# A change to a kernel

A Trainium2 kernel in raw Bass. Each change is traced through the code before it is run; then its result is given, and at the end why.

## The inputs

From the reference program:

~~~python
kernel_name = 'mk_metaformer_d2_conv_nchw256_r2_0f2673'
~~~

The reference program's inputs, by name, type and shape:

~~~text
x: float32 [2, 128, 48, 48]
L0_conv_qkv_w: float32 [384]
L0_conv_qkv_b: float32 [384]
L0_conv_out_w: float32 [128, 128]
L0_conv_pos_table: float32 [225, 8]
L0_ffn_router_w: float32 [8, 128]
L0_ffn_w1: float32 [8, 128, 128]
L0_ffn_b1: float32 [8, 128]
L0_ffn_w2: float32 [8, 128, 128]
L0_ffn_b2: float32 [8, 128]
L1_conv_W1: float32 [1, 1, 9, 1, 1]
L1_conv_W2: float32 [32, 1, 9, 9]
L1_conv_conv1_w: float32 [32, 128]
L1_conv_conv1_b: float32 [32]
L1_conv_conv2_w: float32 [128, 32]
L1_conv_conv2_b: float32 [128]
L1_conv_gn1_g: float32 [32]
L1_conv_gn1_b: float32 [32]
L1_conv_gnm_g: float32 [32]
L1_conv_gnm_b: float32 [32]
L1_conv_gn2_g: float32 [128]
L1_conv_gn2_b: float32 [128]
L1_ffn_gate_w: float32 [128, 16]
L1_ffn_gate_b: float32 [16]
L1_ffn_w1: float32 [16, 128, 256]
L1_ffn_w2: float32 [16, 128, 256]
L1_ffn_w3: float32 [16, 256, 128]
~~~

## The kernel

This version passes the check below. Parts that the changes do not touch are left out, as marked.

~~~python
import concourse.bass as bass
from concourse import mybir
from contextlib import ExitStack
def metaformer_program(nc, x_tok, params, consts, pos_bias, out_wT, conv1_wT, conv2_wT, w2_rows, w1_conv,
                       router_wT, gate_wT, gate_b, moe0_w1, moe0_w2, moe0_b1, moe0_b2, moe1_w12, moe1_w3, out):
    fp32 = mybir.dt.float32
    i32 = mybir.dt.int32
    ALU = mybir.AluOpType
    ACT = mybir.ActivationFunctionType
    AX = mybir.AxisListType.X
    ds = bass.ds
    P = 128
    NB = 2
    IMG = 48
    NT = IMG * IMG
    TT = NT // P
    HEADS, HD, WS, WK = 8, 16, 4, 8
    NW = IMG // WS
    HW_ = NW // 2
    STEPS = 2 * NW
    Q = WS * WS
    KEYS = WK * WK
    GRID = NW + 1
    GROW = GRID * Q
    TG = 3
    NG = TT // TG
    EX = (8, 16)
    RING = 4
    GW = 1
    BITS = 4
    J = -(-((2 * NT + (P - 1) * EX[1]) // P) // RING) * RING
# ... lines 32 to 34 left out
    DN = NB * NG * EX[0]
    DLAG, DRING = 4, 5
    ROWS = EX[0] * TG
# ... lines 38 to 43 left out
    with ctx:
        def sb(name, shape, dt=fp32):
            return ctx.enter_context(nc.sbuf_tensor(name, shape, dt))
        def S(name):
            if name not in names:
                names[name] = ctx.enter_context(nc.semaphore(name))
            return names[name]
        banks = [ctx.enter_context(nc.psum_tensor(f"bank{i}", [P, 512], fp32)) for i in range(8)]
        xs_dram = [nc.dram_tensor(f"sorted_x{b}", (J * P, P), fp32).ap() for b in range(NB)]
        ys_dram = [nc.dram_tensor(f"sorted_y{b}", (J * P, P), fp32).ap() for b in range(NB)]
        xv_dram = [nc.dram_tensor(f"windows{b}", (GRID * GROW, P), fp32).ap() for b in range(NB)]
        comb_dram = [nc.dram_tensor(f"combine{b}", (NG * ROWS, P), fp32).ap() for b in range(NB)]
        XT = [sb(f"residual{b}", [P, TT, P]) for b in range(NB)]
        TN = [sb(f"normed{b}", [P, TT, P]) for b in range(NB)]
        QY = [sb(f"qy{b}", [P, NT]) for b in range(NB)]
        big = sb("padded_or_w12", [P, EX[1] * 512 + 4 * RING * P])
        KG = [big[:, b * GRID * GROW:(b + 1) * GRID * GROW].rearrange("p (y n) -> p y n", n=GROW) for b in range(NB)]
# ... lines 61 to 65 left out
        W12 = big[:, 0:EX[1] * 512].rearrange("p (e h) -> p e h", h=512)
# ... lines 67 to 72 left out
        CM = [sb(f"chan_major{b}", [P, NT]) for b in range(NB)]
# ... lines 74 to 86 left out
        CON = sb("consts", [P, 5 * P + HEADS // 2 + 2 + 32 + 7 * 32 + EMAX + J + TT + RING])
        IDN, TRI, ONE, G2, G8 = (CON[:, k * P:(k + 1) * P] for k in range(5))
# ... lines 89 to 95 left out
        (QW, QB, KW, KB, VW, VB, C1B, N1G, N1B, NMG, NMB, C2B, N2G, N2B) = (PRM[:, k:k + 1] for k in range(14))
# ... lines 97 to 106 left out
        RW = [sb("router_w", [P, EX[0]]), sb("gate_w", [P, EX[1]])]
        GB = sb("gate_b", [P, EX[1]])
        MXS = sb("score_max", [P, 2, HW_])
# ... lines 110 to 116 stand in the diff
        RV4 = sb("route_packed", [P, J // RING])
        EJ = sb("expert_cmp", [P, EMAX * J // 2])
        EPK = [sb(f"experts_of_tiles{b}", [P, WORDS], i32) for b in range(NB)]
        COMB = sb("combine", [P, NG, EX[0], TG])
        POS = [sb(f"slot{b}", [P, 2, TT], i32) for b in range(NB)]
        GATE = [sb(f"gate{b}", [P, 2, TT]) for b in range(NB)]
# ... lines 123 to 133 left out
        CMS = carve(1, 2 * P)[0]
        o = EX[1] * 512
        HB = [big[:, o + k * DG:o + (k + 1) * DG] for k in range(DRING)]
        XG, YG = ([big[:, o + (2 * k + h) * RING * P:o + (2 * k + h + 1) * RING * P].rearrange("p (r c) -> p r c", c=P)
                   for h in range(2)] for k in range(2))
        XS, YS = ([g[h][:, r, :] for h in range(2) for r in range(RING)] for g in (XG, YG))
# ... lines 140 to 144 left out
        def attend(step, n):
            def at(k):
                b, s = divmod(n - k, STEPS)
                return (n - k, b, s // 2) if 0 <= b < NB else None
            step(n % 2, at)
# ... lines 150 to 205 stand in the diff
            eng.wait_ge(S("t_full"), n + 1)
        def t_wait_read(eng, n):
            eng.wait_ge(S(f"t_read{t_banks[n]}"), t_turn[n] + 1)
# ... lines 209 to 214 stand in the diff
                t_wait_read(eng, max(n for n in last if t_banks[n] == k))
        def t_read(ins, n):
# ... lines 217 to 223 stand in the diff
            for k, a in enumerate(srcs):
                ins = nc.tensor.transpose(t_bank(n)[:, k * P:(k + 1) * P], a, IDN)
            ins.then_inc(S("t_full"), 1)
# ... lines 227 to 233 stand in the diff
        def through_buffer(h):
            return (J // RING + 1 - h) // 2
        def ys_free(eng, b, j, r, h):
            if r == 0 and (not isinstance(j, int) or b or j // RING >= 2):
                eng.wait_ge(S(f"ys_out{h}"), (j - RING * h) * (16 // (2 * RING)) + 16 * b * through_buffer(h))
        def gather_part(t):
            return t // TG if t < TT - 1 else NG
        def run(**phases):
            for name, *where in order:
                if name in phases:
                    phases[name](*where)
        def tile_groups(eng, b, step, lag, experts=True):
            E = EX[1]
# ... lines 247 to 275 left out
        def _(sp):
# ... lines 277 to 283 left out
            for dst, src in ((C1W, conv1_wT), (C2W, conv2_wT), (W1C, w1_conv), (RW[0], router_wT), (RW[1], gate_wT), (GB, gate_b)):
                sp.dma_start(dst[:, :], src).then_inc(S("small_in"), 16)
            sp.dma_start(W2R[:, :, :], w2_rows).then_inc(S("small_in"), 16)
# ... lines 287 to 289 left out
            sp.dma_start(B2D[:, :], moe0_b2).then_inc(S("moe0_in"), 16)
            sp.dma_start(W3[:, :, :, :], moe1_w3).then_inc(S("moe1_in"), 16)
# ... lines 292 to 320 stand in the diff
                    src = grid(b)[row + yb][hf:hf + NW].rearrange("(n w x) q c -> w (x q) n c", w=2, x=2)
                    for wl in range(2):
                        p0 = KEYS * wl + 2 * Q * yb
                        sp.dma_start(VT[n % 4][p0:p0 + 2 * Q], src[wl]).then_inc(S(f"v_in{n % 4}"), 16)
            def zero_fill(b):
                v = xs_dram[b].rearrange("(n r p) c -> n p r c", p=P, r=RING)
# ... lines 327 to 333 stand in the diff
                sp.dma_start(CMT[b][0:ROWS, :, :], comb_dram[b].rearrange("(g r) p -> r g p", r=ROWS)).then_inc(S(f"comb_rows{b}"), 16)
            def gates(k):
                b, q = divmod(k, 2 * NG)
                if k >= 3:
                    sp.wait_ge(S("gated"), 4 * (k - 2))
                rows = comb_dram[b][q * 4 * TG:(q + 1) * 4 * TG, :].rearrange("r p -> (r p)")
                sp.dma_start(GB_[k % 3].rearrange("p e n -> p (e n)"), rows.unsqueeze(0).broadcast_to([P, 4 * DG])).then_inc(S(f"gates{k % 3}"), 16)
            def moe(b):
# ... lines 342 to 364 left out
                for q in range(2 * turns, n):
                    if q + 2 < n:
                        load(q + 2, q % 2)
                    elif q == n - 1 and b == 0:
# ... lines 369 to 391 stand in the diff
            moe(0)
            moe(1)
            for b in range(NB):
                for g in range(NG):
                    sp.wait_ge(S("out_ready"), b * NG + g + 1)
                    sp.dma_start(out[b, :, g * TG:(g + 1) * TG, :], XT[b][:, g * TG:(g + 1) * TG, :]).then_inc(S("out_stored"), 16)
            sp.wait_ge(S("out_stored"), 16 * NB * NG)
        @block.gpsimd
        def _(pool):
# ... lines 401 to 440 left out
                nc.gpsimd.tensor_tensor(pn, pe_, RRC[:, hf, :].unsqueeze(2).broadcast_to([P, HW_, KEYS]), ALU.mult).then_inc(S("probs"), 1)
            def att(hf, at):
# ... lines 443 to 449 left out
                if at(-2):
                    queries(*at(-2))
# ... lines 452 to 458 stand in the diff
                    k = n // 4
                    pool.wait_ge(S("gelu"), n + 1)
                    if n % 4 == 0:
                        pool.wait_ge(S(f"gates{k % 3}"), 16 * (k // 3 + 1))
                    nc.gpsimd.tensor_tensor(HB[n % DRING], HB[n % DRING], GB_[k % 3][:, n % 4, :], ALU.mult).then_inc(S("gated"), 1)
            def pad(b):
                if b == 1:
                    pool.wait_ge(S("y_used"), DN)
# ... lines 467 to 488 left out
        def _(pe):
# ... lines 490 to 532 left out
            def att(hf, at):
# ... lines 534 to 539 left out
                if at(-1):
                    scores(*at(-1))
# ... lines 542 to 580 stand in the diff
                        pe.wait_ge(S("gelu"), n - 1)
                    nc.tensor.matmul(banks[HBANK[n % 2]][:, 0:DG], W1E[:, e, :], CM[b][:, g * DG:(g + 1) * DG],
                                     start=True, stop=True).then_inc(S("h_full"), 1)
                def ym(n):
                    gg, e = divmod(n, EX[0])
                    b, g = divmod(gg, NG)
                    acc = banks[YBANK[gg % 2]]
                    pe.wait_ge(S("gated"), n + 1)
# ... lines 589 to 594 stand in the diff
                    for t in range(TG):
                        ins = nc.tensor.matmul(acc[:, t * P:(t + 1) * P], HB[n % DRING][:, t * P:(t + 1) * P], W2E[:, e, :],
                                               start=False, stop=(e == EX[0] - 1 and t == TG - 1))
# ... lines 598 to 602 left out
            def route_b(b):
                E = EX[1]
                pe.wait_ge(S("chosen"), b + 1)
                nc.tensor.matmul(banks[6][:, 0:TT * E], TRI, RT[:, 5, 0:TT * E], start=True, stop=True)
# ... lines 607 to 613 stand in the diff
                def tx(j, r, h):
                    if r == 0:
# ... lines 616 to 618 left out
                    nc.tensor.transpose(banks[r % 2][:, 0:P], XS[h * RING + r], IDN).then_inc(S("x_transposed"), 1)
# ... lines 620 to 648 left out
            def group_stats(name, b):
# ... lines 650 to 653 left out
                nc.tensor.matmul(gn_cols((name, b)), mat, GVB[b][:, 0:2], start=True, stop=True).then_inc(S("gn_sum"), 1)
# ... lines 655 to 661 stand in the diff
                for hh in range(2):
# ... lines 663 to 665 left out
                ins.then_inc(S("conv1"), 1)
            def taps(b, first, last):
                if first == 0:
                    pe.wait_ge(S("hp_ready"), b + 1)
                    if b == 0:
                        pe.wait_ge(S("toeplitz"), 4)
                    else:
                        pe.wait_ge(S("y_read"), NB * NG)
                for m in range(first, last):
                    hh, n = divmod(m, KA * KX)
                    a, kx = divmod(n, KX)
                    ins = nc.tensor.matmul(banks[TAP[b][hh]][:, 0:HALF], TOEP[:, n, :],
                                           HP[b][:, hh * NW // 2 + a:hh * NW // 2 + a + NW // 2, kx:kx + IMG],
                                           start=(n == 0), stop=(n == KA * KX - 1))
                if last == 2 * KA * KX:
                    ins.then_inc(S("conv2"), 1)
            def conv2(b, n):
# ... lines 683 to 690 left out
                nc.tensor.matmul(banks[UP[b][n % k]][:, 0:HALF], C2W[32 * r:32 * r + 32, :], HC[b][32 * r:32 * r + 32, hh, :],
                                 start=True, stop=True).then_inc(S("up"), 1)
# ... lines 693 to 705 stand in the diff
                t_read(nc.scalar.activation(dst[:, g * TG * P:(g + 1) * TG * P], t_bank(n)[:, 0:TG * P], ACT.Copy), n)
            def lna(b, g):
                if b == 0 and g == 0:
                    act.wait_ge(S("q_scaled"), 1)
                n = group_no[("LNA", b, g)]
# ... lines 711 to 717 stand in the diff
                if n >= 2:
                    act.wait_ge(S("probs"), n - 1)
                nc.scalar.activation(PE_[hf], SB_[hf], ACT.Exp).then_inc(S("exps"), 1)
            def outs(n):
                hf = n % 2
                act.wait_ge(S("p_transposed"), n + 1)
# ... lines 724 to 731 left out
            def o_out(n, b, row):
# ... lines 733 to 738 left out
            def y_out(b, row):
                act.wait_ge(S("projected"), row + 1 + b * NW)
                nc.scalar.activation(QY[b][:, :].rearrange("p (r w h q) -> p r w h q", w=HW_, h=2, q=Q)[:, row].rearrange("p w h q -> p h w q"),
                                     banks[1][:, 0:NW * Q].rearrange("p (h w q) -> p h w q", h=2, q=Q), ACT.Copy).then_inc(S("attn_y"), 1)
            def att(hf, at):
# ... lines 744 to 748 left out
                    outs(at(3)[0])
# ... lines 750 to 756 stand in the diff
                    act.wait_ge(S("h_full"), n + 1)
# ... lines 758 to 760 left out
                    nc.scalar.activation(HB[n % DRING], banks[HBANK[n % 2]][:, 0:DG], ACT.Gelu, bias=B1C[:, e:e + 1]).then_inc(S("gelu"), 1)
            def moe(b):
# ... lines 763 to 792 left out
            def conv1(b):
# ... lines 794 to 810 left out
            def conv2(b, n):
# ... lines 812 to 814 left out
                nc.scalar.activation(cm[:, hh * NW * NW // 2:(hh + 1) * NW * NW // 2, r, :],
                                     banks[UP[b][n % len(UP[b])]][:, 0:HALF].rearrange("p (n x) -> p n x", x=WS),
                                     ACT.Identity, bias=C2B).then_inc(S("up_out"), 1)
            def conv_out(b, g):
                norm = gn_coef("XU", b)
                cols = slice(g * DG, (g + 1) * DG)
                nc.scalar.activation(QY[b][:, cols], CM[b][:, cols], ACT.Relu, **norm).then_inc(S("z3_ready"), 1)
            def route_a(l, b, g):
                if l == 1:
# ... lines 824 to 830 stand in the diff
            chain = [0]
            def link(ins):
                chain[0] += 1
                ins.then_inc(S("dve_chain"), 1)
                dve.wait_ge(S("dve_chain"), chain[0])
            tt, ts = nc.vector.tensor_tensor, nc.vector.tensor_scalar
            def tile_stats(b, g):
                for t in range(g * TG, (g + 1) * TG):
                    ins = nc.vector.bn_stats(STT[b][:, t, :], XT[b][:, t, :])
                if g == NG - 1:
# ... lines 841 to 865 stand in the diff
                ts(QS[:, 1:2], QB, HD ** -0.5, None, ALU.mult).then_inc(S("q_scaled"), 1)
                for a in range(2):
                    ins = ts(OWP[:, a, :], OWT[:, :], PAR[:, a:a + 1], None, ALU.mult)
                link(ins)
# ... lines 870 to 875 stand in the diff
                link(nc.vector.tensor_copy(right[:, NW, 0:NW], right[:, NW - 1, 0:NW, :, WS - 1:WS].broadcast_to([P, NW, WS, WS])))
                rows = KG[k].rearrange("p y (x a e) -> p y a x e", a=WS, e=WS)
                nc.vector.tensor_copy(rows[:, NW], rows[:, NW - 1, WS - 1:WS].broadcast_to([P, WS, GRID, WS])).then_inc(S("edge"), 1)
# ... lines 879 to 888 left out
            def sums(n):
# ... lines 890 to 895 left out
                nc.vector.reciprocal(RRC[:, hf, :], RSM[:, hf, :]).then_inc(S("rsum"), 1)
            def att(hf, at):
# ... lines 898 to 901 left out
            def add_group(m, b, g):
# ... lines 903 to 932 stand in the diff
                    link(nc.vector.tensor_reduce(v[2], row(0), AX, ALU.max))
# ... lines 934 to 960 stand in the diff
            def added(gg):
                b, g = divmod(gg, NG)
                if g == 0:
                    dve.wait_ge(S(f"normed_added{b}"), NG)
                dve.wait_ge(S("y_used"), EX[0] * (gg + 1))
                xt = XT[b][:, g * TG:(g + 1) * TG, :]
                tt(xt, xt, banks[YBANK[gg % 2]][:, 0:DG].rearrange("p (t c) -> p t c", c=P), ALU.add).then_inc(S("y_read"), 1)
                if g:
# ... lines 969 to 973 left out
            def slots(b):
                l, E = 1, EX[1]
                c = TT * E
                row, v, over_e, over_t = route_views(l)
# ... lines 978 to 1014 left out
            def moe(b):
# ... lines 1016 to 1020 left out
                def first(j, r):
# ... lines 1022 to 1024 left out
                    tt(HID[r][:, :], SG[r % 2][:, :], banks[2 + r % 2][:, 256:512], ALU.mult).then_inc(S("hid1"), 1)
                def step(j, r, h, expert, load):
# ... lines 1027 to 1029 left out
                    if ok(0):
                        weights(j, r, expert(0))
# ... lines 1032 to 1038 stand in the diff
                for g in range(NG):
                    for part in range(g, g + (2 if g == NG - 1 else 1)):
                        tiles = [t for t in range(g * TG, (g + 1) * TG) if gather_part(t) == part]
                        dve.wait_ge(S(f"gathered{part}"), 16 * 2 * len(tiles) * (b + 1))
                        for k in range(2):
                            for t in tiles:
                                ins = nc.vector.scalar_tensor_tensor(XT[b][:, t, :], G[k][:, t, :], GATE[b][:, k, t:t + 1], XT[b][:, t, :], ALU.mult, ALU.add)
# ... lines 1046 to 1068 left out
            def conv1(b):
# ... lines 1070 to 1075 left out
            def conv2(b):
                dve.wait_ge(S("z_ready"), b + 1)
                dve.wait_ge(S("up_out"), 8 * (b + 1))
                gn(("XU", b), [CM[b][:, k * NT // 6:(k + 1) * NT // 6] for k in range(6)], N2G, N2B)
            def conv_sum(b, g):
# ... lines 1081 to 1089 stand in the diff
    P, E, J, TT = 128, 16, 52, 18
    p = np.arange(P)
# ... lines 1092 to 1100 left out
def kernel(**inputs):
# ... lines 1102 to 1106 left out
    P = 128
# ... lines 1108 to 1114 left out
    index = ((qi - 4 * ky - ty + 7) * 15 + (qj - 4 * kx - tx + 7)).reshape(16, 64)
# ... lines 1116 to 1138 left out
    for name in arrays:
        arrays[name] = np.ascontiguousarray(arrays[name])
        args.append(nc.dram_tensor("in_" + name, arrays[name].shape, _mybir.dt.from_np(arrays[name].dtype), kind="ExternalInput").ap())
    args.append(nc.dram_tensor("out", (2, P, 18, P), _mybir.dt.float32, kind="ExternalOutput").ap())
# ... lines 1143 to 1146 left out
~~~

## The check

Each version is built for the chip and then run in the instruction-level simulator with its race detector on. The run must end, and the outputs must be finite and agree with the reference within bounds. A version can fail by a data race, a semaphore race, a deadlock, NaN or inf, wrong values, a read of memory that it has not written, or a refusal by the build. The simulator fills memory that was never written with NaN and refuses most reads of bytes that still belong to an earlier tile.

## Change 1, to the kernel above

~~~diff
--- before.py
+++ after.py
@@ -110,7 +110,7 @@
         RSM = sb("prob_sum", [P, 2, HW_])
         RRC = sb("prob_rsum", [P, 2, HW_])
         STT = [sb(f"ln_stats{b}", [P, TT, 6]) for b in range(NB)]
-        LNV = sb("ln_values", [P, 6, TT])
+        LNV = [sb(f"ln_values{k}", [P, 7, TT]) for k in range(2)]
         RT = sb("route", [P, 6, EMAX * TT])
         RS = sb("route_small", [P, 8, EMAX])
         RV = sb("route_rows", [P, 4, TT])
@@ -150,56 +150,79 @@
         block = ctx.enter_context(nc.Block())
         def groups(kind, *where):
             return [(kind, *where, g) for g in range(NG)]
-        def spread(first, last, pieces):
-            marks = {}
-            for n, *some in pieces:
-                marks.setdefault(n, []).extend(some)
-            assert all(first <= n < last for n in marks)
-            for n in range(first, last):
-                yield ("D", n)
-                yield from marks.get(n, ())
         def every(start, step, pieces):
             return [(start + int(k * step), piece) for k, piece in enumerate(pieces)]
         def taps(b, first, last):
             return [("XT", b, m, min(m + 3, last)) for m in range(first, last, 3)]
+        def normed(*ln):
+            return [("LN", *ln), ("SQ", *ln), ("LV", *ln), *groups("LT", *ln)]
+        def choice(l, b, first, last):
+            return [("RC", l, b, k) for k in range(first, last)]
         def routing(l, b):
-            return [("LN", "LR", l, b), ("SQ", "LR", l, b), *groups("LT", "LR", l, b), *groups("RT", l, b)]
-        def normed(*ln):
-            return [("LN", *ln), ("SQ", *ln), *groups("LT", *ln)]
-        half = DN // 2
-        early = dict(every(1, 1, [*groups("ST", 1), ("LN", "LNA", 1), ("SQ", "LNA", 1)]) + every(10, 1, groups("LT", "LNA", 1)) + [(17, ("EDGE", 1))])
-        early_t = dict(every(11, 1, groups("LNA", 1)))
-        order = [("PRE",), *groups("ST", 0), *normed("LNA", 0), *groups("LNA", 0), ("EDGE", 0)]
-        for n in range(NB * STEPS + 8):
-            order += [("A", n), *[d[n] for d in (early, early_t) if n in d]]
-        order += [*groups("YA", 0), *routing(0, 0), *groups("AN", "LR", 0, 0)]
-        order += spread(0, 4, [])
-        order += [("RC", 0, 0), ("RE", 0, 0), ("RX", 0), *groups("YA", 1), ("LN", "LR", 0, 1), ("SQ", "LR", 0, 1), *groups("LT", "LR", 0, 1)]
-        order += spread(4, half + DLAG, [
-            *every(10, 1, groups("RT", 0, 1)), *every(12, 4, groups("AN", "LR", 0, 1)),
-            (17, ("RC", 0, 1)), (19, ("RE", 0, 1)), (33, ("RX", 1))])
-        order += normed("XL", 0)
-        order += spread(half + DLAG, DN + DLAG, [
-            *every(58, 1, groups("XG", 0)), *every(60, 3, groups("AN", "XL", 0)),
-            (65, ("XC", 0)), (66, ("XCE", 0), ("GN", "XC", 0)), (69, ("GS", "XC", 0)), (71, ("GQ", "XC", 0)), (73, ("XCH", 0)),
-            *every(75, 1, taps(0, 0, 54)), (93, ("GN", "XM", 0)), (95, ("GS", "XM", 0)), (97, ("GQ", "XM", 0)), (98, ("XMH", 0))])
-        order += [*normed("XL", 1), *[("XU", 0, n) for n in range(8)], ("GN", "XU", 0), ("GS", "XU", 0), ("GQ", "XU", 0),
-                  *groups("XUH", 0), *groups("XG", 1), ("XC", 1), ("XCE", 1), ("GN", "XC", 1), ("GS", "XC", 1), ("GQ", "XC", 1), ("XCH", 1),
-                  *taps(1, 0, 9), *groups("XZ", 0), *groups("AN", "XL", 1), *taps(1, 9, 24),
-                  *routing(1, 0), *taps(1, 24, 36), ("RC", 1, 0), ("RE", 1, 0), *taps(1, 36, 54), ("RS", 0),
-                  ("GN", "XM", 1), ("GS", "XM", 1), ("GQ", "XM", 1), ("XMH", 1), *[("XU", 1, n) for n in range(8)],
-                  ("GN", "XU", 1), ("GS", "XU", 1), ("GQ", "XU", 1), *groups("XUH", 1), *groups("XZ", 1),
-                  *routing(1, 1), ("RC", 1, 1), ("RE", 1, 1), ("RS", 1),
+            return [*normed("LR", l, b), *groups("RT", l, b), ("LG", l, b), ("RC", l, b, 0), ("RE", l, b)]
+        def beside(kind, first, last, pieces):
+            marks = {}
+            for n, piece in pieces:
+                marks.setdefault(n, []).append(piece)
+            assert all(first <= n < last for n in marks)
+            for n in range(first, last):
+                yield (kind, n)
+                yield from marks.get(n, ())
+        half, shared = DN // 2, NB * STEPS
+        order = [("PRE",), *groups("ST", 0), *normed("LNA", 0)]
+        for g in range(NG):
+            order += [("LNA", 0, g), ("KE", 0, g)]
+        order += [("EDGE", 0)]
+        order += beside("A", 0, shared + 8, [
+            *every(0, 0.5, groups("ST", 1)), (2, ("LN", "LNA", 1)), (2, ("SQ", "LNA", 1)), (3, ("LV", "LNA", 1)), *every(3, 1, groups("LT", "LNA", 1)),
+            *every(5, 2, groups("LNA", 1)), *every(6, 2, groups("KE", 1)), (17, ("EDGE", 1)),
+            *every(12, 4, groups("YA", 0)), *every(13, 4, groups("YS", 0)),
+            (34, ("LN", "LR", 0, 0)), (34, ("SQ", "LR", 0, 0)), (35, ("LV", "LR", 0, 0)), *every(36, 1, groups("LT", "LR", 0, 0)),
+            *every(37, 1.5, groups("RT", 0, 0)), (46, ("LG", 0, 0)), (47, ("RC", 0, 0, 0)), (47, ("RE", 0, 0)), *every(48, 1, choice(0, 0, 1, 6)),
+            (53, ("RX", 0)), *every(36, 4, groups("YA", 1)[:5]), *every(37, 4, groups("YS", 1)[:5])])
+        order += [("YA", 1, NG - 1), ("YS", 1, NG - 1), ("LN", "LR", 0, 1)]
+        order += beside("D", 0, half + DLAG, [
+            (3, ("SQ", "LR", 0, 1)), (3, ("LV", "LR", 0, 1)), *every(5, 2, groups("LT", "LR", 0, 1)), *every(7, 2, groups("RT", 0, 1)),
+            *every(2, 4, groups("AN", "LR", 0, 0)), (19, ("LG", 0, 1)), (20, ("RC", 0, 1, 0)), (21, ("RE", 0, 1)), *every(22, 1, choice(0, 1, 1, 6)),
+            (33, ("RX", 1)), *every(28, 4, groups("AN", "LR", 0, 1))])
+        order += [("LN", "XL", 0)]
+        order += beside("D", half + DLAG, DN + DLAG, [
+            (52, ("SQ", "XL", 0)), (52, ("LV", "XL", 0)), *every(53, 1, groups("LT", "XL", 0)), *every(54, 1, groups("XG", 0)),
+            *every(56, 2, groups("AN", "XL", 0)), (61, ("XC", 0)), (62, ("XCE", 0)), (62, ("GN", "XC", 0)), (65, ("GS", "XC", 0)), (67, ("GQ", "XC", 0)),
+            (69, ("XCH", 0)), *every(71, 1, taps(0, 0, 54)), (89, ("GN", "XM", 0)), (91, ("GS", "XM", 0)), (93, ("GQ", "XM", 0)), (95, ("XMH", 0)),
+            *every(96, 1, [("XU", 0, n) for n in range(4)])])
+        order += [*normed("XL", 1), *[("XU", 0, n) for n in range(4, 8)], ("GN", "XU", 0), *groups("XG", 1), ("GS", "XU", 0), ("GQ", "XU", 0),
+                  ("XC", 1), ("XCE", 1), ("GN", "XC", 1), ("GS", "XC", 1), ("GQ", "XC", 1), ("XCH", 1), *groups("XUH", 0),
+                  *taps(1, 0, 9), *groups("XZ", 0), *groups("AN", "XL", 1), *taps(1, 9, 24), *routing(1, 0), *taps(1, 24, 54),
+                  *choice(1, 0, 1, 6), ("GN", "XM", 1), ("GS", "XM", 1), ("RP", 0), ("GQ", "XM", 1), ("XMH", 1), ("RS", 0),
+                  *[("XU", 1, n) for n in range(8)], ("GN", "XU", 1), ("GS", "XU", 1), ("GQ", "XU", 1), *groups("XUH", 1), *groups("XZ", 1),
+                  *routing(1, 1), *choice(1, 1, 1, 6), ("RP", 1), ("RS", 1),
                   *[("M", b) for b in range(NB)], *[("F", b) for b in range(NB)]]
-        group_no = {ph: k for k, ph in enumerate(ph for ph in order if ph[0] in ("LNA", "YA", "RT", "XG", "XZ"))}
+        group_no = {ph: k for k, ph in enumerate(ph for ph in order if ph[0] in ("LNA", "YA", "RT", "LG", "RX", "XG", "XZ"))}
         lns = [ph[1:] for ph in order if ph[0] == "LN"]
         gns = [ph[1:] for ph in order if ph[0] == "GN"]
         normed_by = {"LNA": ("LNA",), "XG": ("XL",), "RT": ("LR",)}
-        in_attention = [ph[0] == "LNA" and ph[1] == 1 for ph in group_no]
+        first_a, last_a = order.index(("A", 0)), order.index(("A", shared + 7))
+        in_attention = [first_a < order.index(ph) < last_a for ph in group_no]
         t_banks = []
         for inside in in_attention:
             t_banks.append(0 if inside or not t_banks else 1 - t_banks[-1])
         t_turn = [t_banks[:n].count(k) for n, k in enumerate(t_banks)]
+        behind_attention = max(n for n, inside in enumerate(in_attention) if inside) + 1
+        def on_act(*ph):
+            *ln, g = ph
+            return ln[0] in ("LNA", "LR", "XL") and not (g % 2 == 0 and tuple(ln) in (("LNA", 0), ("XL", 1), ("LR", 1, 0), ("LR", 1, 1)))
+        lt_of = {k: [ph[1:] for ph in order if ph[0] == "LT" and on_act(*ph[1:]) == k] for k in (False, True)}
+        def ln_set(ln):
+            return LNV[lns.index(ln) % 2]
+        def ln_wait(eng, *ph):
+            k = on_act(*ph)
+            eng.wait_ge(S("ln_done_act" if k else "ln_done_dve"), lt_of[k].index(ph) + 1)
+        def ln_wait_all(eng, *ln):
+            for k in (False, True):
+                mine = [g for g in range(NG) if on_act(*ln, g) == k]
+                if mine:
+                    ln_wait(eng, *ln, mine[-1])
         def t_bank(n):
             return banks[t_banks[n]]
         def t_wait_full(eng, n):
@@ -209,6 +232,8 @@
         def t_wait_bank(eng, n):
             if t_turn[n]:
                 eng.wait_ge(S(f"t_read{t_banks[n]}"), t_turn[n])
+            if n >= behind_attention:
+                eng.wait_ge(S("attn_y"), NB * NW)
         def t_wait_all_read(eng, *ph):
             last = [group_no[(*ph, g)] for g in range(NG)]
             for k in sorted({t_banks[n] for n in last}):
@@ -217,7 +242,7 @@
             ins.then_inc(S(f"t_read{t_banks[n]}"), 1)
         def normed_group(pe, *ph):
             kind, *where, b, g = ph
-            pe.wait_ge(S("ln_done"), lns.index((*normed_by[kind], *where, b)) * NG + g + 1)
+            ln_wait(pe, *normed_by[kind], *where, b, g)
             pe_group(pe, group_no[ph], [TN[b][:, g * TG + k, :] for k in range(TG)])
         def pe_group(pe, n, srcs):
             t_wait_bank(pe, n)
@@ -227,7 +252,7 @@
         C1 = ((6, 7), (2, 3))
         TAP = ((6, 7), (4, 5))
         UP = ((6, 7), (4, 5, 3, 2))
-        HBANK, YBANK, LBANK, XBANK = (2, 3), (4, 5), (7, 2), 6
+        HBANK, YBANK = (2, 3), (4, 5)
         def gn_cols(ph):
             name, b = ph
             return banks[{"XC": C1, "XM": TAP, "XU": UP}[name][b][0]][:, DG:DG + 2]
@@ -292,29 +317,29 @@
             def grid(b):
                 return xv_dram[b].rearrange("(y x n) c -> y x n c", y=GRID, x=GRID)
             def windows_out(b):
-                sp.wait_ge(S("ln_done"), (lns.index(("LNA", b)) + 1) * NG)
+                ln_wait_all(sp, "LNA", b)
                 two = grid(b)[0:NW].rearrange("(g two) x n c -> two g x n c", two=2)
                 tn = TN[b][:, :, :].rearrange("p (g k) c -> p k g c", k=TG)
                 for k, half, x0, p0, p1 in ((0, 0, 0, 0, P), (1, 0, 8, 0, P // 2), (1, 1, 0, P // 2, P), (2, 1, 4, 0, P)):
                     dst = two[half][:, x0:x0 + (p1 - p0) // Q].rearrange("g x n c -> (x n) g c")
                     sp.dma_start(dst, tn[p0:p1, k]).then_inc(S(f"window_rows{b}"), 16)
-            def window_edges(b):
+            def window_right(b):
                 v = grid(b)
                 sp.wait_ge(S(f"window_rows{b}"), 64)
                 right = v[0:NW].rearrange("y x (a e) c -> x y a e c", e=WS)
                 for e in range(WS):
                     sp.dma_start(right[NW][:, :, e], right[NW - 1][:, :, WS - 1]).then_inc(S(f"window_right{b}"), 16)
+            def window_bottom(b):
                 sp.wait_ge(S(f"window_right{b}"), 16 * WS)
-                rows = xv_dram[b].rearrange("(y x a f) c -> y a x (f c)", y=GRID, x=GRID, a=WS)
-                for a in range(WS):
-                    sp.dma_start(rows[NW][a], rows[NW - 1][WS - 1]).then_inc(S(f"window_bottom{b}"), 16)
+                rows = xv_dram[b].rearrange("(y x a f) c -> y x a (f c)", y=GRID, x=GRID, a=WS)
+                sp.dma_start(rows[NW], rows[NW - 1][:, WS - 1:WS].broadcast_to([GRID, WS, WS * P])).then_inc(S(f"window_bottom{b}"), 16)
             def values(n):
                 b, s = divmod(n, STEPS)
                 row, hf = divmod(s, 2)
                 if s == 0:
                     sp.wait_ge(S(f"window_right{b}"), 16 * WS)
                 if s == STEPS - 2:
-                    sp.wait_ge(S(f"window_bottom{b}"), 16 * WS)
+                    sp.wait_ge(S(f"window_bottom{b}"), 16)
                 if n >= 4:
                     sp.wait_ge(S("weighed"), n - 3)
                 for yb in range(2):
@@ -327,7 +352,7 @@
                 for n in range(J // RING):
                     sp.dma_start(v[n], ZER[:, :].rearrange("p (r c) -> p r c", c=P)).then_inc(S(f"sorted_zero{b}"), 16)
             def combine_rows(b):
-                sp.wait_ge(S("comb_out"), b + 1)
+                t_wait_read(sp, group_no[("RX", b)])
                 sp.dma_start(comb_dram[b][0:P, :], CMS[:, 0:P]).then_inc(S(f"comb_stored{b}"), 16)
                 sp.dma_start(comb_dram[b][P:NG * ROWS, :], CMS[0:NG * ROWS - P, P:2 * P]).then_inc(S(f"comb_stored{b}"), 16)
                 sp.wait_ge(S(f"comb_stored{b}"), 32)
@@ -369,23 +394,33 @@
                         load_first(1)
                     store(q, q % 2)
             windows_out(0)
-            window_edges(0)
+            window_right(0)
             for n in range(NB * STEPS):
-                if n == STEPS - 4:
+                values(n)
+                if n == 3:
+                    window_bottom(0)
+                if n == 8:
                     windows_out(1)
-                if n == STEPS - 2:
-                    window_edges(1)
-                values(n)
+                if n == 10:
+                    window_right(1)
+                if n == 13:
+                    window_bottom(1)
+            combine_rows(0)
+            sp.wait_ge(S("probs"), NB * STEPS)
+            gates(0)
+            sp.wait_ge(S("p_transposed"), NB * STEPS)
+            gates(1)
+            sp.wait_ge(S("weighed"), NB * STEPS)
+            gates(2)
             sp.wait_ge(S("attn_y"), NB * NW)
             sp.wait_ge(S("scores"), NB * STEPS)
-            sp.wait_ge(S("weighed"), NB * STEPS)
-            sp.dma_start(W12, moe1_w12).then_inc(S("moe1_in"), 16)
-            combine_rows(0)
-            for k in range(10):
+            for k in range(3, 4 * NG):
                 gates(k)
-            combine_rows(1)
-            for k in range(10, 4 * NG):
-                gates(k)
+                if k - 3 < EX[1] // 2:
+                    e = 2 * (k - 3)
+                    sp.dma_start(W12[:, e:e + 2], moe1_w12[:, e:e + 2]).then_inc(S("moe1_in"), 16)
+                if k == 2 * NG - 1:
+                    combine_rows(1)
             sp.wait_ge(S("zeros_set"), 1)
             for b in range(NB):
                 zero_fill(b)
@@ -452,7 +487,7 @@
             def add_normed(*ph):
                 *ln, g = ph
                 b, tiles = ln[-1], slice(g * TG, (g + 1) * TG)
-                pool.wait_ge(S("ln_done"), lns.index(tuple(ln)) * NG + g + 1)
+                ln_wait(pool, *ph)
                 nc.gpsimd.tensor_tensor(XT[b][:, tiles, :], XT[b][:, tiles, :], TN[b][:, tiles, :], ALU.add).then_inc(S(f"normed_added{b}"), 1)
             def dense(n):
                 if n < DN:
@@ -542,39 +577,31 @@
                 if at(4):
                     weigh(at(4)[0])
             def attended(b, g):
-                if g == 0:
-                    pe.wait_ge(S("attn_y"), NB * NW)
+                pe.wait_ge(S("attn_y"), b * NW + 2 * g + 2)
                 pe_group(pe, group_no[("YA", b, g)], [QY[b][:, (g * TG + k) * P:(g * TG + k + 1) * P] for k in range(TG)])
-            def route_a(l, b, g):
-                E = EX[l]
-                if g == 0:
-                    if l == 0 and b == 0:
-                        pe.wait_ge(S("small_in"), 16 * 7)
-                    elif l == 0:
-                        pe.wait_ge(S("logit_shift"), 1)
-                def logits(g):
-                    t_wait_read(pe, group_no[("RT", l, b, g)])
-                    for t in range(g * TG, (g + 1) * TG):
-                        ins = nc.tensor.matmul(banks[LBANK[l]][:, t * E:(t + 1) * E], CM[b][:, t * P:(t + 1) * P], RW[l][:, :], start=True, stop=True)
-                    return ins
-                normed_group(pe, "RT", l, b, g)
-                if g:
-                    logits(g - 1)
-                if g == NG - 1:
-                    logits(g).then_inc(S("logits"), 1)
+            def logits(l, b):
+                E, n = EX[l], group_no[("LG", l, b)]
+                if l == 0 and b == 0:
+                    pe.wait_ge(S("small_in"), 16 * 7)
+                t_wait_all_read(pe, "RT", l, b)
+                t_wait_bank(pe, n)
+                for t in range(TT):
+                    ins = nc.tensor.matmul(t_bank(n)[:, t * E:(t + 1) * E], CM[b][:, t * P:(t + 1) * P], RW[l][:, :], start=True, stop=True)
+                ins.then_inc(S("t_full"), 1)
             def comb_rows(b):
+                n = group_no[("RX", b)]
                 pe.wait_ge(S("comb_set"), b + 1)
-                if b:
-                    pe.wait_ge(S("comb_out"), b)
+                t_wait_bank(pe, n)
                 c = COMB[:, :, :, :].rearrange("p g e t -> p (g e t)")
-                nc.tensor.transpose(banks[XBANK][:, 0:P], c[:, 0:P], IDN)
-                nc.tensor.transpose(banks[XBANK][0:NG * ROWS - P, P:2 * P], c[:, P:NG * ROWS], IDN).then_inc(S("comb_t"), 1)
+                nc.tensor.transpose(t_bank(n)[:, 0:P], c[:, 0:P], IDN)
+                nc.tensor.transpose(t_bank(n)[0:NG * ROWS - P, P:2 * P], c[:, P:NG * ROWS], IDN).then_inc(S("t_full"), 1)
             def dense(n):
                 def hid(n):
                     b, m = divmod(n, NG * EX[0])
                     g, e = divmod(m, EX[0])
                     if n == 0:
                         pe.wait_ge(S("moe0_in"), 64)
+                        pe.wait_ge(S("biased"), NB * STEPS)
                     if e == 0:
                         t_wait_read(pe, group_no[("RT", 0, b, g)])
                     if n >= 2:
@@ -589,6 +616,7 @@
                     if e == 0:
                         if g == 0:
                             pe.wait_ge(S(f"comb_rows{b}"), 16)
+                            pe.wait_ge(S("pt_out"), NB * STEPS)
                         if gg >= 2:
                             pe.wait_ge(S("y_read"), gg - 1)
                         nc.tensor.matmul(acc[:, 0:DG], CMT[b][0:ROWS, g, :], B2D[:, :], start=True, stop=False)
@@ -607,7 +635,7 @@
                 nc.tensor.matmul(banks[7][:, 0:TT * E], ONE, RT[:, 5, 0:TT * E], start=True, stop=True).then_inc(S("prefix"), 1)
             def moe(b):
                 if b == 0:
-                    pe.wait_ge(S("moe1_in"), 32)
+                    pe.wait_ge(S("moe1_in"), 16 * (1 + EX[1] // 2))
                     for k in range(NB):
                         t_wait_all_read(pe, "RT", 1, k)
                 pe.wait_ge(S(f"experts{b}"), 1)
@@ -655,7 +683,7 @@
             def conv1(b):
                 t_wait_all_read(pe, "XG", b)
                 if b == 0:
-                    pe.wait_ge(S("comb_out"), NB)
+                    pe.wait_ge(S("o_out"), NB * STEPS)
                 else:
                     pe.wait_ge(S("gelu"), DN)
                 xin = QY[b][:, :].rearrange("p (n y x) -> p n y x", y=WS, x=WS)
@@ -693,13 +721,26 @@
             def conv_sum(b, g):
                 pe.wait_ge(S("z3_ready"), b * NG + g + 1)
                 pe_group(pe, group_no[("XZ", b, g)], [QY[b][:, (g * TG + k) * P:(g * TG + k + 1) * P] for k in range(TG)])
-            run(LNA=lambda *w: normed_group(pe, "LNA", *w), A=lambda n: attend(att, n), YA=attended, RT=route_a, RX=comb_rows, D=dense, RS=route_b, M=moe,
-                XG=lambda *w: normed_group(pe, "XG", *w), XC=conv1, XT=taps, GS=group_stats, XU=conv2, XZ=conv_sum)
+            run(LNA=lambda *w: normed_group(pe, "LNA", *w), A=lambda n: attend(att, n), YA=attended, RT=lambda *w: normed_group(pe, "RT", *w), LG=logits, RX=comb_rows,
+                D=dense, RP=route_b, M=moe, XG=lambda *w: normed_group(pe, "XG", *w), XC=conv1, XT=taps, GS=group_stats, XU=conv2, XZ=conv_sum)
         @block.scalar
         def _(act):
             def sqrt_of(*ph):
                 act.wait_ge(S("ln_var"), lns.index(ph) + 1)
-                nc.scalar.activation(LNV[:, 4, :], LNV[:, 3, :], ACT.Sqrt).then_inc(S("ln_std"), 1)
+                lv = ln_set(ph)
+                nc.scalar.activation(lv[:, 4, :], lv[:, 3, :], ACT.Sqrt).then_inc(S("ln_std"), 1)
+            def normalize(*ph):
+                *ln, g = ph
+                ln, b = tuple(ln), ln[-1]
+                if not on_act(*ph):
+                    return
+                lv = ln_set(ln)
+                act.wait_ge(S("ln_coef"), lns.index(ln) + 1)
+                if ln == ("LR", 0, b):
+                    act.wait_ge(S(f"window_rows{b}"), 64)
+                for t in range(g * TG, (g + 1) * TG):
+                    ins = nc.scalar.activation(TN[b][:, t, :], XT[b][:, t, :], ACT.Identity, bias=lv[:, 6, t:t + 1], scale=lv[:, 5, t:t + 1])
+                ins.then_inc(S("ln_done_act"), 1)
             def evac(dst, *ph):
                 n, g = group_no[ph], ph[-1]
                 t_wait_full(act, n)
@@ -711,7 +752,6 @@
                 t_wait_full(act, n)
                 src = t_bank(n)[:, 0:TG * P]
                 nc.scalar.activation(QY[b][:, g * TG * P:(g + 1) * TG * P], src, ACT.Identity, bias=QS[:, 1:2], scale=QS[:, 0:1]).then_inc(S("q_ready"), 1)
-                t_read(nc.scalar.activation(KG[b][:, 2 * g:2 * g + 2, 0:NW * Q], src.rearrange("p (v n) -> p v n", v=2), ACT.Identity, bias=KB, scale=KW), n)
             def expo(n):
                 hf = n % 2
                 act.wait_ge(S("shifted"), n + 1)
@@ -750,7 +790,10 @@
                 if hf == 0 and at(8):
                     y_out(*at(8)[1:])
             def logit_exp(l, b):
-                act.wait_ge(S("logit_shift"), l * NB + b + 1)
+                if l == 0:
+                    t_wait_read(act, group_no[("LG", l, b)])
+                else:
+                    act.wait_ge(S("logit_shift"), b + 1)
                 nc.scalar.activation(RT[:, 1, 0:TT * EX[l]], RT[:, 0, 0:TT * EX[l]], ACT.Exp).then_inc(S("logit_exp"), 1)
             def dense(n):
                 if n < DN:
@@ -824,7 +867,7 @@
                     act.wait_ge(S("z3_ready"), (b + 1) * NG)
                 evac(CM[b], "RT", l, b, g)
             act.wait_ge(S("consts_in"), 64)
-            run(SQ=sqrt_of, LNA=lna, A=lambda n: attend(att, n), RT=route_a, RE=logit_exp, D=dense, M=moe,
+            run(SQ=sqrt_of, LT=normalize, LNA=lna, A=lambda n: attend(att, n), RT=route_a, RE=logit_exp, D=dense, M=moe,
                 XG=lambda b, g: evac(QY[b], "XG", b, g), XCE=conv1, GQ=gn_sqrt, XCH=conv_padded, XMH=conv_mid, XU=conv2, XUH=conv_out)
         @block.vector
         def _(dve):
@@ -841,25 +884,30 @@
                     link(ins)
             def layer_norm(*ph):
                 b, eps = ph[-1], 1e-5 if ph[0] == "LR" else 1e-6
+                n, lv = lns.index(ph), ln_set(ph)
+                if n >= 2:
+                    ln_wait_all(dve, *lns[n - 2])
                 me, ve, mo, vo = (STT[b][:, :, k] for k in (1, 2, 4, 5))
-                tt(LNV[:, 0, :], me, mo, ALU.add)
-                tt(LNV[:, 1, :], me, mo, ALU.subtract)
-                link(tt(LNV[:, 2, :], ve, vo, ALU.add))
-                ts(LNV[:, 0, :], LNV[:, 0, :], 0.5, None, ALU.mult)
-                link(tt(LNV[:, 1, :], LNV[:, 1, :], LNV[:, 1, :], ALU.mult))
-                link(nc.vector.scalar_tensor_tensor(LNV[:, 3, :], LNV[:, 1, :], float(P // 4), LNV[:, 2, :], ALU.mult, ALU.add))
-                ts(LNV[:, 3, :], LNV[:, 3, :], 1.0 / P, eps, ALU.mult, ALU.add).then_inc(S("ln_var"), 1)
+                tt(lv[:, 0, :], me, mo, ALU.add)
+                tt(lv[:, 1, :], me, mo, ALU.subtract)
+                link(tt(lv[:, 2, :], ve, vo, ALU.add))
+                ts(lv[:, 0, :], lv[:, 0, :], 0.5, None, ALU.mult)
+                link(tt(lv[:, 1, :], lv[:, 1, :], lv[:, 1, :], ALU.mult))
+                link(nc.vector.scalar_tensor_tensor(lv[:, 3, :], lv[:, 1, :], float(P // 4), lv[:, 2, :], ALU.mult, ALU.add))
+                ts(lv[:, 3, :], lv[:, 3, :], 1.0 / P, eps, ALU.mult, ALU.add).then_inc(S("ln_var"), 1)
+            def coefficients(*ph):
+                lv = ln_set(ph)
+                dve.wait_ge(S("ln_std"), lns.index(ph) + 1)
+                link(nc.vector.reciprocal(lv[:, 5, :], lv[:, 4, :]))
+                nc.vector.scalar_tensor_tensor(lv[:, 6, :], lv[:, 0, :], -1.0, lv[:, 5, :], ALU.mult, ALU.mult).then_inc(S("ln_coef"), 1)
             def normalize(*ph):
                 *ln, g = ph
-                ln, b = tuple(ln), ln[-1]
-                if g == 0:
-                    dve.wait_ge(S("ln_std"), lns.index(ln) + 1)
-                    if ln == ("LR", 0, b):
-                        dve.wait_ge(S(f"window_rows{b}"), 64)
-                    link(nc.vector.reciprocal(LNV[:, 5, :], LNV[:, 4, :]))
+                b, lv = ln[-1], ln_set(tuple(ln))
+                if on_act(*ph):
+                    return
                 for t in range(g * TG, (g + 1) * TG):
-                    ins = ts(TN[b][:, t, :], XT[b][:, t, :], LNV[:, 0, t:t + 1], LNV[:, 5, t:t + 1], ALU.subtract, ALU.mult)
-                ins.then_inc(S("ln_done"), 1)
+                    ins = ts(TN[b][:, t, :], XT[b][:, t, :], lv[:, 0, t:t + 1], lv[:, 5, t:t + 1], ALU.subtract, ALU.mult)
+                ins.then_inc(S("ln_done_dve"), 1)
             def prepare():
                 dve.wait_ge(S("consts_in"), 64)
                 ts(QS[:, 0:1], QW, HD ** -0.5, None, ALU.mult)
@@ -870,6 +918,10 @@
             def first_stats(b, g):
                 dve.wait_ge(S(f"x_in{b}"), 16)
                 tile_stats(b, g)
+            def keys(b, g):
+                n = group_no[("LNA", b, g)]
+                dve.wait_ge(S("q_ready"), b * NG + g + 1)
+                t_read(ts(KG[b][:, 2 * g:2 * g + 2, 0:NW * Q], t_bank(n)[:, 0:TG * P].rearrange("p (v n) -> p v n", v=2), KW, KB, ALU.mult, ALU.add), n)
             def edges(k):
                 t_wait_all_read(dve, "LNA", k)
                 right = KG[k].rearrange("p y (x a e) -> p x y a e", a=WS, e=WS)
@@ -903,30 +955,38 @@
                 t_wait_full(dve, m)
                 xt = XT[b][:, g * TG:(g + 1) * TG, :]
                 t_read(tt(xt, xt, t_bank(m)[:, 0:TG * P].rearrange("p (t c) -> p t c", c=P), ALU.add), m)
-                t_wait_read(dve, m)
-                tile_stats(b, g)
             def attended(b, g):
                 add_group(group_no[("YA", b, g)], b, g)
+            def attended_stats(b, g):
+                t_wait_read(dve, group_no[("YA", b, g)])
+                tile_stats(b, g)
             def route_views(l):
                 E = EX[l]
                 return (lambda k: RT[:, k, 0:TT * E].rearrange("p (t e) -> p t e", e=E), [RV[:, k, :] for k in range(4)],
                         lambda v: v.unsqueeze(2).broadcast_to([P, TT, E]), lambda v: v.unsqueeze(1).broadcast_to([P, TT, E]))
-            def choose(l, b):
+            def choose(l, b, piece):
                 E, n = EX[l], l * NB + b
                 c = TT * E
                 row, v, over_e, over_t = route_views(l)
-                dve.wait_ge(S("logits"), n + 1)
-                lg = banks[LBANK[l]][:, 0:c].rearrange("p (t e) -> p t e", e=E)
-                if l:
-                    link(tt(row(0), lg, over_t(GB[:, :]), ALU.add))
-                    lg = row(0)
-                link(nc.vector.tensor_reduce(v[0], lg, AX, ALU.max))
-                tt(row(0), lg, over_e(v[0]), ALU.subtract).then_inc(S("logit_shift"), 1)
-                dve.wait_ge(S("logit_exp"), n + 1)
-                link(nc.vector.tensor_reduce(v[0], row(1), AX, ALU.add))
-                link(nc.vector.reciprocal(v[1], v[0]))
-                link(tt(row(1), row(1), over_e(v[1]), ALU.mult))
-                for k in range(2):
+                if piece == 0:
+                    m = group_no[("LG", l, b)]
+                    t_wait_full(dve, m)
+                    lg = t_bank(m)[:, 0:c].rearrange("p (t e) -> p t e", e=E)
+                    if l == 0:
+                        link(nc.vector.tensor_reduce(v[0], lg, AX, ALU.max))
+                        t_read(tt(row(0), lg, over_e(v[0]), ALU.subtract), m)
+                    else:
+                        t_read(tt(row(0), lg, over_t(GB[:, :]), ALU.add), m)
+                        t_wait_read(dve, m)
+                        link(nc.vector.tensor_reduce(v[0], row(0), AX, ALU.max))
+                        tt(row(0), row(0), over_e(v[0]), ALU.subtract).then_inc(S("logit_shift"), 1)
+                if piece == 1:
+                    dve.wait_ge(S("logit_exp"), n + 1)
+                    link(nc.vector.tensor_reduce(v[0], row(1), AX, ALU.add))
+                    link(nc.vector.reciprocal(v[1], v[0]))
+                    link(tt(row(1), row(1), over_e(v[1]), ALU.mult))
+                if piece in (2, 3):
+                    k = piece - 2
                     link(nc.vector.tensor_reduce(v[k], row(1), AX, ALU.max))
                     link(tt(row(0), row(1), over_e(v[k]), ALU.is_equal))
                     link(tt(row(0), row(0), over_t(REV[:, 0:E]), ALU.mult))
@@ -934,27 +994,30 @@
                     link(tt(row(2 + k), row(0), over_e(v[2]), ALU.is_equal))
                     if k == 0:
                         link(nc.vector.scalar_tensor_tensor(row(1), row(2), -2.0, row(1), ALU.mult, ALU.add))
-                if l:
-                    tt(row(5), row(2), row(3), ALU.add).then_inc(S("chosen"), 1)
-                link(tt(v[2], v[0], v[1], ALU.add))
-                if l == 0:
-                    link(nc.vector.tensor_scalar_max(v[2], v[2], 1e-12))
-                link(nc.vector.reciprocal(v[3], v[2]))
-                tt(GATE[b][:, 0, :], v[0], v[3], ALU.mult)
-                ins = tt(GATE[b][:, 1, :], v[1], v[3], ALU.mult)
-                if l == 0:
-                    link(ins)
+                if piece == 4:
+                    if l:
+                        tt(row(5), row(2), row(3), ALU.add).then_inc(S("chosen"), 1)
+                    link(tt(v[2], v[0], v[1], ALU.add))
+                    if l == 0:
+                        link(nc.vector.tensor_scalar_max(v[2], v[2], 1e-12))
+                    link(nc.vector.reciprocal(v[3], v[2]))
+                    tt(GATE[b][:, 0, :], v[0], v[3], ALU.mult)
+                    ins = tt(GATE[b][:, 1, :], v[1], v[3], ALU.mult)
+                    if l == 0:
+                        link(ins)
+                if piece == 5 and l == 0:
                     tt(row(0), row(2), over_e(GATE[b][:, 0, :]), ALU.mult)
                     link(tt(row(1), row(3), over_e(GATE[b][:, 1, :]), ALU.mult))
                     parts = [RT[:, k, 0:c].rearrange("p (g t e) -> p g t e", e=E, t=TG) for k in range(2)]
                     tt(COMB[:, :, :, :].rearrange("p g e t -> p g t e"), parts[0], parts[1], ALU.add).then_inc(S("comb_set"), 1)
             def comb_rows(b):
-                dve.wait_ge(S("comb_t"), b + 1)
+                m = group_no[("RX", b)]
+                t_wait_full(dve, m)
                 if b:
                     dve.wait_ge(S("comb_stored0"), 32)
                 n = NG * ROWS - P
-                nc.vector.tensor_copy(CMS[:, 0:P], banks[XBANK][:, 0:P])
-                nc.vector.tensor_copy(CMS[0:n, P:2 * P], banks[XBANK][0:n, P:2 * P]).then_inc(S("comb_out"), 1)
+                link(nc.vector.tensor_copy(CMS[:, 0:P], t_bank(m)[:, 0:P]))
+                t_read(nc.vector.tensor_copy(CMS[0:n, P:2 * P], t_bank(m)[0:n, P:2 * P]), m)
             def dense(n):
                 if n >= DLAG and (n - DLAG) % EX[0] == EX[0] - 1:
                     added((n - DLAG) // EX[0])
@@ -1032,7 +1095,7 @@
                     if ok(2):
                         first(j - 2, (r + 2) % RING)
                 if b == 0:
-                    dve.wait_ge(S("moe1_in"), 32)
+                    dve.wait_ge(S("moe1_in"), 16 * (1 + EX[1] // 2))
                 dve.wait_ge(S(f"experts{b}"), 1)
                 tile_groups(dve, b, step, 4)
             def combine(b):
@@ -1081,9 +1144,11 @@
                 if g == 0:
                     dve.wait_ge(S(f"normed_added{b}"), 2 * NG)
                 add_group(group_no[("XZ", b, g)], b, g)
+                t_wait_read(dve, group_no[("XZ", b, g)])
+                tile_stats(b, g)
             def group_norm(name, b):
                 {"XC": conv1, "XM": conv_mid, "XU": conv2}[name](b)
-            run(PRE=prepare, ST=first_stats, LN=layer_norm, LT=normalize, EDGE=edges, A=lambda n: attend(att, n), YA=attended, RC=choose, RX=comb_rows, D=dense, RS=slots, M=moe,
+            run(PRE=prepare, ST=first_stats, LN=layer_norm, LV=coefficients, LT=normalize, KE=keys, EDGE=edges, A=lambda n: attend(att, n), YA=attended, YS=attended_stats, RC=choose, RX=comb_rows, D=dense, RS=slots, M=moe,
                 GN=group_norm, XZ=conv_sum, F=combine)
 def constants():
     import numpy as np
~~~

### Trace

**Step 1. Hunks in order.**
- `LNV` becomes two tensors of 7 rows.
- `order` is rebuilt. Layer-norm phases split into `LN/SQ/LV/LT`, and `KE`, `YS`, `LG`, `RP` and pieces of `RC` are new. Image 0's routing and most of `YA` move among the `A` steps, and `AN LR 0 0` moves among the `D` steps.
- `group_no` now counts `LG` and `RX`. `in_attention` goes by position. `on_act`, `ln_wait` and `ln_wait_all` split `ln_done` into `ln_done_act` and `ln_done_dve`.
- `t_wait_bank` gains an `attn_y` wait. `LBANK` and `XBANK` go.
- SP: `window_bottom` is one broadcast DMA, `values`, `gates` and `combine_rows` are reordered, and `W12` arrives in 8 pieces.
- Pool: `add_normed` uses `ln_wait`.
- PE: `attended` waits per group. `logits` and `comb_rows` use transpose banks. There are new waits on `biased`, `pt_out` and `o_out`.
- ACT: `normalize` is added and the `KG` write is removed.
- DVE: `coefficients`, `keys`, `attended_stats`, a pieced `choose` and a linked `comb_rows`.

**Step 2. Can the two `LNV` sets be overwritten early?** The `LN` order is LNA0, LNA1, LR00, LR01, XL0, XL1, LR10, LR11. Set 0 is reused at n=2, where `ln_wait_all(dve, *lns[n - 2])` waits for LNA0's last ACT group and last DVE group. Row 6 is read only by ACT after `ln_coef`, and row 5 is linked before row 6 reads it. New rows are written before use. The sets are sound.

**Step 3. `KG` moved to DVE.** ACT reads the bank for `QY` and increments `q_ready`. DVE waits `b * NG + g + 1`, then reads the same bank and posts `t_read`. The two readers cannot overlap, which matters because the Trainium skill's PSUM page counts two engines reading one bank and quadrant as a collision. PE's rewrite waits on `t_read`. The operands (PSUM input, per-partition scalars, SBUF output) are legal for VectorE.

**Step 4. Are the transpose banks counted right?** PE issues LNA, YA, RT, LG, RX, XG and XZ in `order`, so `t_full` at n+1 is exact. Inside attention every one takes bank 0, as LNA 1 did before. `YA 1 5` comes after `A(55)`, so it takes bank 1 and waits `attn_y` 24. `LG` uses at most 18*16 = 288 columns, within one bank. This closes with `t_wait_bank`.

**Step 5. Is `YA` early enough to read unfinished rows?** Group g is 384 columns, which is two rows of 192. The wait is `b * NW + 2 * g + 2`: 2 for g=0 and 12 for g=5 of image 0. `y_out` delivers row 2g+1 at `A(10+4g)` and `YA 0 g` stands after `A(12+4g)`. For image 1 these are `A(34+4g)` against 36+4g. No stall arises.

**Step 6. Windows.** `rows[NW]` is [13, 4, 512], and the source [13, 1, 512] is broadcast to that shape. One DMA gives 16, and `values` waits 16 at s=22. `windows_out(1)` at n=8 needs LNA 1 normalized, which ACT does after `A(3)` to `A(8)`. `values(8)` needs `weighed` 5, from earlier steps. This runs on.

**Step 7. `W12` pieces.** k runs from 3 to 23, and k-3 < 8 gives pieces e = 0, 2, ..., 14. With the `W3` load, that is 9*16 = 144, matching `16 * (1 + EX[1] // 2)`. The `KG` bytes beneath are covered by the `scores` wait. `CMS` is written at `A(53)` now, but `carve` is left out, so its overlay cannot be judged.

**Step 8. Does `AN LR 0 0` inside the D phases stall anything?** The diff has `*every(2, 4, groups("AN", "LR", 0, 0))`. NG = 18/3 = 6, so the positions are 2, 6, 10, 14, 18 and 22. `beside` yields `("D", n)` and then its marks, so the sixth add stands behind `D(22)` on the pool queue.
- Pool `dense(22)`: `pool.wait_ge(S("gelu"), n + 1)`, that is gelu >= 23.
- ACT's gelu 22 waits `h_full` 23, which is PE `hid(22)`.
- DVE: `(n - DLAG) % EX[0] == EX[0] - 1` first holds at n = 4+7 = 11, so `added(0)` runs there. With g == 0 it executes `dve.wait_ge(S(f"normed_added{b}"), NG)`, which needs 6 adds. Only five stand at or before `D(18)`.
- PE: `ym(16)` has gg=2 and e=0, so it waits `y_read` >= gg-1 = 1. That increment comes only from `added(0)` first.

**Step 9. Is `ym(16)` issued before `hid(22)`?** PE's dispatch lines after `ym` are left out. The printed lag is DLAG = 4: the loop ends at `DN + DLAG`, and DVE uses n-DLAG. That puts `ym(16)` at `D(20)`. The ring agrees: `HB[n % DRING]` has five slots, so product 21 shares slot 1 with product 16, and gelu 21 must not overwrite it before `ym(16)` reads it. `hid(22)` at `D(22)` is therefore behind `ym(16)`.

The circle is: PE at `ym(16)` waits for DVE's `y_read`; DVE at `added(0)` waits for the pool's sixth `normed_added0`; the pool is held in `dense(21)` or `dense(22)` for a gelu; ACT waits for `h_full`; PE cannot issue that `hid`.

**Step 10. Could anything else release it?** `normed_added0` is incremented only by `add_normed`, and the six XL adds stand after `D(56)`. The pool queue is in order (the Trainium skill gives strict FIFO), so the sixth add cannot pass `dense(22)`. In the former order all six came before `D(0)`, so the same wait was met at once. For image 1 the adds stand at 28 to 48, while `added(6)` is at n = 4+55 = 59, so that half is clear.

**Step 11. Remaining places.** `choose` piece 0 for l=1 waits for its own `t_read` before reducing, and l=0 links the maximum before the subtraction. `comb_rows` links its first copy, so SP's wait on the second covers both. TN rewrites for XL 0 follow `normed_added0` through `added`, the statistics and `ln_coef`. Nothing earlier breaks on the printed lines.

**Step 12. Weighing.** The cycle of steps 8 and 9 depends only on program order and counts, so it occurs on every schedule. The unseen overlay of `CMS` is only a possibility. The forecast is that the run stops in the first expert layer, with PE at `ym(16)`, DVE at `added(0)` and the pool short of its sixth add.

Verdict before the run: it deadlocks (chance of passing: 4 in 100).

### Result

The version deadlocked.

~~~text
DeadlockException: Deadlock detected!
simulate(): machine quiescent with 44 timeline(s) still parked — deadlock:
  core 0 I-1010: parked on SemWait { wait: SyncWait { sync_type: semaphore, id: 155, ant_name: Some("gelu"), wait_mode: sem_ge_imm, wait_value: Some(22), wait_reg: None }, receive_overhead_ns: 35 }
  core 0 I-364: parked on SemWait { wait: SyncWait { sync_type: semaphore, id: 129, ant_name: Some("gated"), wait_mode: sem_ge_imm, wait_value: Some(24), wait_reg: None }, receive_overhead_ns: 0 }
  core 0 I-3785: parked on SemWait { wait: SyncWait { sync_type: semaphore, id: 176, ant_name: Some("y_read"), wait_mode: sem_ge_imm, wait_value: Some(1), wait_reg: None }, receive_overhead_ns: 29 }
[cut]
~~~

## Trying a fix

Steps 8 and 9 found this fault. The message shows PE at `ym(16)` wanting `y_read` 1, Pool in `dense(21)` wanting `gelu` 22 and SP in `gates(8)` wanting `gated` 24. The sixth add needs a place ahead of `dense(21)`; spacing the adds by 3 supplies it.

~~~diff
--- before.py
+++ after.py
@@ -184,5 +184,5 @@
         order += beside("D", 0, half + DLAG, [
             (3, ("SQ", "LR", 0, 1)), (3, ("LV", "LR", 0, 1)), *every(5, 2, groups("LT", "LR", 0, 1)), *every(7, 2, groups("RT", 0, 1)),
-            *every(2, 4, groups("AN", "LR", 0, 0)), (19, ("LG", 0, 1)), (20, ("RC", 0, 1, 0)), (21, ("RE", 0, 1)), *every(22, 1, choice(0, 1, 1, 6)),
+            *every(2, 3, groups("AN", "LR", 0, 0)), (19, ("LG", 0, 1)), (20, ("RC", 0, 1, 0)), (21, ("RE", 0, 1)), *every(22, 1, choice(0, 1, 1, 6)),
             (33, ("RX", 1)), *every(28, 4, groups("AN", "LR", 0, 1))])
         order += [("LN", "XL", 0)]
~~~

The adds now stand at 2, 5, 8, 11, 14 and 17. Pool reaches the sixth without `ym(16)`, so `added(0)` can post `y_read` 1. The adds keep their `ln_wait`, and no count changes. Image 1 still has its last add at 48, before `added(6)` at 59. The main risk is a second fault in the later layers, which the deadlock kept from running; left-out overlays there cannot be judged. Chance of passing: 82 in 100.

The patched version passed the check.

The run confirms that six adds spaced by 3 end the deadlock; the patched version was not run on a chip. The patch cures the fault: the sixth add follows `D(17)`, ahead of `dense(21)`, and the change's interleaving stays. It gives up the wider spacing, and DVE still waits at `D(11)` for all six adds, so `added(0)` cannot overlap the later ones. That Pool reaches `D(17)` without `ym(16)` rests partly on left-out PE lines. The printed lines show no second place to mend.

## Why change 1 failed

A wait for a count can be met only when no increment that it needs stands, on its in-order queue, behind work that needs, directly or through other engines, what the waiter posts after the wait. The rule comes from the code's program order and the strict FIFO of the Trainium skill's PSUM page.

The kernel before the change kept the same wait, but all six adds of image 0 stood before `D(0)`, so it was met.

A chip would hang as well (not run): each engine's wait stands earlier in its queue than the increment another needs.

The trace in hindsight. The forecast was right. Step 8 decided it, by setting the six positions against `added(0)` at `D(11)`; steps 9 and 10 closed the circle.

Step 9 rested on left-out PE lines for `ym(16)` at `D(20)`; the parked waits support it, and they settle "`dense(21)` or `dense(22)`" as the former. The wait of DVE at `added(0)` is not in the printed part of the message; it follows from the code, and the passing patch bears it out. Step 7 left the `CMS` overlay open, because `carve` is not printed. The failing run does not settle it; the patched version, which leaves that placement unchanged, passed the check. The run showed no second fault.

To carry over. When a reordering spreads a producer's phases among steps that used to follow them all, recheck every consumer that waits for a count of its increments: none that the wait needs may sit behind a queue entry that needs, directly or through other engines, what that consumer posts after the wait.
